# A change to a kernel

A Trainium2 kernel in Tile for eight cores. Each change is traced through the code before it is run; then its result is given, and at the end why.

## The inputs

From the reference program:

~~~python
kernel_name = 'mk_adaln_ffn_d1_seqx_r4_25146e'
~~~

The reference program's inputs, by name, type and shape, before any split over the cores:

~~~text
x: bfloat16 [2, 1024, 256]
fside_Bx1x1024x16_0: bfloat16 [2, 1, 256, 16]
cond_1024: bfloat16 [2, 256]
L0_cond_W: bfloat16 [256, 256]
L0_cond_fc_bias: bfloat16 [256]
L0_ffn_router_weight: bfloat16 [256, 16]
L0_ffn_gate_up_proj: bfloat16 [16, 256, 256]
L0_ffn_gate_up_proj_bias: bfloat16 [16, 256]
L0_ffn_down_proj: bfloat16 [16, 128, 256]
L0_ffn_down_proj_bias: bfloat16 [16, 256]
~~~

## The kernel

This version passes the check below.

~~~python
import concourse.bass as bass
import concourse.tile as tile
from concourse import mybir
from concourse.libnrt import PhysicalAddress, get_dma_mask_from_physical
from concourse.replica_groups import logical_to_physical_core_id
BF = mybir.dt.bfloat16
F32 = mybir.dt.float32
ACTF = mybir.ActivationFunctionType
OP = mybir.AluOpType
AX = mybir.AxisListType
ET = mybir.EngineType
E = 16
ALPHA = 1.702
LIMIT = 7.0
NEG = -3.0e38
def input_shard_spec():
    return {
        "x": ("core_a", ("core_b", "hbm"), None),
        "fside_Bx1x1024x16_0": ("core_a", None, None, None),
        "cond_1024": ("core_a", None),
    }
def kernel(tc, ins, outs):
    nc = tc.nc
    out = outs[0]
    x = ins["x"].rearrange("a t h -> (a t) h")
    fs = ins["fside_Bx1x1024x16_0"].rearrange("a b i r -> (a b i) r")
    cond = ins["cond_1024"]
    W = ins["L0_cond_W"]
    fcb = ins["L0_cond_fc_bias"]
    rw = ins["L0_ffn_router_weight"]
    gup = ins["L0_ffn_gate_up_proj"]
    gub = ins["L0_ffn_gate_up_proj_bias"]
    dwn = ins["L0_ffn_down_proj"]
    dwb = ins["L0_ffn_down_proj_bias"]
    with (
        tc.tile_pool(name="sb", bufs=1) as sb,
        tc.tile_pool(name="dr", bufs=1, space=bass.MemoryType.DRAM) as dr,
        tc.tile_pool(name="acc", bufs=1, space=bass.MemoryType.PSUM) as pacc,
        tc.tile_pool(name="misc", bufs=1, space=bass.MemoryType.PSUM) as pm,
        tc.tile_pool(name="gu", bufs=5, space=bass.MemoryType.PSUM) as pgu,
    ):
        x_sb = sb.tile([128, 2, 256], BF, name="x_sb")
        w_sb = sb.tile([128, 2, 256], BF, name="w_sb")
        f_sb = sb.tile([128, 2, 16], BF, name="f_sb")
        bias2 = sb.tile([2, 256], BF, name="bias2")
        ones2 = sb.tile([2, 256], BF, name="ones2")
        rw_sb = sb.tile([128, 2, 16], BF, name="rw_sb")
        gub_sb = sb.tile([16, 256], BF, name="gub_sb")
        dwb_sb = sb.tile([16, 256], BF, name="dwb_sb")
        ident = sb.tile([128, 128], BF, name="ident")
        identf = sb.tile([128, 128], F32, name="identf")
        gw = [sb.tile([128, 2, 2, 256], BF, name=f"gw{i}") for i in range(8)]
        dw = [sb.tile([128, 4, 256], BF, name=f"dw{i}") for i in range(4)]
        nc.sync.dma_start(out=x_sb[:], in_=x.rearrange("(p j) h -> p j h", j=2))
        nc.scalar.dma_start(out=w_sb[:], in_=W.rearrange("(p j) i -> p j i", j=2))
        nc.scalar.dma_start(out=f_sb[:], in_=fs.rearrange("(c p) r -> p c r", c=2))
        nc.sync.dma_start(out=bias2[0:1, :], in_=fcb[:].unsqueeze(0))
        nc.sync.dma_start(out=bias2[1:2, :], in_=cond[:, :])
        nc.scalar.dma_start(out=rw_sb[:], in_=rw.rearrange("(p j) e -> p j e", j=2))
        nc.scalar.dma_start(out=gub_sb[:], in_=gub[:, :])
        nc.scalar.dma_start(out=dwb_sb[:], in_=dwb[:, :])
        for i in range(8):
            nc.sync.dma_start(out=gw[i][:], in_=gup[2 * i:2 * i + 2].rearrange("e (p j) f -> p e j f", j=2))
        for i in range(4):
            nc.sync.dma_start(out=dw[i][:], in_=dwn[4 * i:4 * i + 4].rearrange("e p h -> p e h"))
        nc.scalar.preload_act_table(ACTF.Gelu)
        nc.gpsimd.memset(identf[:], 0.0)
        nc.gpsimd.affine_select(out=identf[:], in_=identf[:], compare_op=OP.not_equal, fill=1.0,
                                base=0, pattern=[[-1, 128]], channel_multiplier=1)
        nc.vector.tensor_copy(ident[:], identf[:])
        nc.vector.memset(ones2[:], 1.0)
        lgp = sb.tile([128, 2, 24], F32, name="lgp")
        vals = sb.tile([128, 2, 8], F32, name="vals")
        nc.vector.memset(lgp[:], NEG)
        nc.vector.memset(vals[:], NEG)
        ftp = pm.tile([16, 2, 128], BF, name="ftp", tag="m")
        for c in range(2):
            nc.tensor.transpose(ftp[:, c, :], f_sb[:, c, :], ident[:])
        ft = sb.tile([16, 256], BF, name="ft")
        fts = sb.tile([16, 256], BF, name="fts")
        nc.vector.tensor_copy(ft[:], ftp[:].rearrange("r c p -> r (c p)"))
        nc.vector.tensor_scalar(fts[:], ftp[:].rearrange("r c p -> r (c p)"), 1.0 / 4096.0, None, OP.mult)
        xtp = pm.tile([128, 2, 2, 128], BF, name="xtp", tag="m")
        xt = sb.tile([128, 2, 256], BF, name="xt")
        for c in range(2):
            for j in range(2):
                nc.tensor.transpose(xtp[:, c, j, :], x_sb[:, j, c * 128:(c + 1) * 128], ident[:])
        nc.scalar.copy(xt[:, 0, :], xtp[:, 0].rearrange("p j t -> p (j t)"))
        nc.vector.tensor_copy(xt[:, 1, :], xtp[:, 1].rearrange("p j t -> p (j t)"))
        weff = sb.tile([128, 2, 2, 128], BF, name="weff")
        wp = pm.tile([128, 2, 2, 128], F32, name="wp", tag="m")
        for c in range(2):
            for j in range(2):
                nc.tensor.matmul(wp[:, c, j, :], w_sb[:, j, c * 128:(c + 1) * 128], ident[:], start=True, stop=False)
                nc.tensor.matmul(wp[:, c, j, :], ft[:, c * 128:(c + 1) * 128],
                                 fts[:, j:256:2], start=False, stop=True)
        nc.vector.tensor_copy(weff[:, 0], wp[:, 0])
        nc.scalar.copy(weff[:, 1], wp[:, 1])
        ht = sb.tile([128, 2, 256], BF, name="ht")
        yp = pm.tile([128, 2, 256], F32, name="yp", tag="m")
        for j in range(2):
            nc.tensor.matmul(yp[:, j, :], bias2[:, j:256:2], ones2[:], start=True, stop=False)
            for c in range(2):
                nc.tensor.matmul(yp[:, j, :], weff[:, c, j, :], xt[:, c, :], start=False, stop=(c == 1))
            nc.scalar.activation(ht[:, j, :], yp[:, j, :], ACTF.Gelu)
        gbp = pm.tile([128, 2, 16], BF, name="gbp", tag="m")
        nc.tensor.transpose(gbp[:, 0, :], gub_sb[:, 0:256:2], ident[0:16, 0:16])
        nc.tensor.transpose(gbp[:, 1, :], gub_sb[:, 1:256:2], ident[0:16, 0:16])
        gb = sb.tile([128, 2, 16], F32, name="gb")
        nc.vector.tensor_copy(gb[:, 0, :], gbp[:, 0, :])
        nc.vector.tensor_scalar(gb[:, 1, :], gbp[:, 1, :], 1.0, None, OP.add)
        lp = pm.tile([128, 2, 16], F32, name="lp", tag="m")
        for t in range(2):
            for j in range(2):
                nc.tensor.matmul(lp[:, t, :], ht[:, j, t * 128:(t + 1) * 128], rw_sb[:, j, :],
                                 start=(j == 0), stop=(j == 1))
        nc.vector.tensor_copy(lgp[:, :, 0:16], lp[:])
        top = sb.tile([128, 2, 8], F32, name="top")
        rep = sb.tile([128, 2, 24], F32, name="rep")
        for t in range(2):
            nc.vector.max(top[:, t, :], lgp[:, t, 0:16])
        nc.vector.tensor_copy(vals[:, :, 0:2], top[:, :, 0:2])
        for t in range(2):
            nc.vector.match_replace(rep[:, t, :], vals[:, t, :], lgp[:, t, :], 3.0e38)
        msk = sb.tile([128, 2, 16], F32, name="msk")
        nc.vector.tensor_tensor(msk[:], rep[:, :, 0:16], lgp[:, :, 0:16], OP.not_equal)
        ms = sb.tile([128, 2], F32, name="ms")
        nc.vector.tensor_reduce(ms[:], top[:, :, 0:2], AX.X, OP.add)
        zz = sb.tile([128, 2, 16], F32, name="zz")
        nc.vector.scalar_tensor_tensor(zz[:], lgp[:, :, 0:16], 2.0, ms[:].unsqueeze(2).to_broadcast([128, 2, 16]),
                                       OP.mult, OP.subtract)
        th = sb.tile([128, 2, 16], F32, name="th")
        nc.scalar.activation(th[:], zz[:], ACTF.Tanh, scale=0.5)
        sc = sb.tile([128, 2, 16], F32, name="sc")
        nc.vector.scalar_tensor_tensor(sc[:], th[:], 1.0, msk[:], OP.add, OP.mult)
        stp = pm.tile([16, 2, 128], F32, name="stp", tag="m")
        for t in range(2):
            nc.tensor.transpose(stp[:, t, :], sc[:, t, :], identf[:])
        st = sb.tile([16, 256], BF, name="st")
        sta = sb.tile([16, 256], BF, name="sta")
        nc.vector.tensor_scalar(sta[:], stp[:].rearrange("e t p -> e (t p)"), 0.5 / ALPHA, None, OP.mult)
        nc.vector.tensor_scalar(st[:], stp[:].rearrange("e t p -> e (t p)"), 0.5, None, OP.mult)
        sdr = dr.tile([16, 256], BF, name="sdr")
        nc.sync.dma_start(out=sdr[:], in_=sta[:])
        sbc = sb.tile([128, 16, 256], BF, name="sbc")
        for q in range(4):
            nc.sync.dma_start(out=sbc[:, 4 * q:4 * q + 4, :].rearrange("p e t -> p (e t)"),
                              in_=sdr[4 * q:4 * q + 4, :].rearrange("e t -> (e t)").partition_broadcast(128))
        acc = [pacc.tile([128, 256], F32, name=f"accp{t}") for t in range(2)]
        gm = sb.tile([128, 16, 256], BF, name="gm")
        uu = sb.tile([128, 16, 256], BF, name="uu")
        ac = sb.tile([128, 16, 256], BF, name="ac")
        for t in range(2):
            nc.tensor.matmul(acc[t][:], ident[:], x_sb[:, t, :], start=True, stop=False)
        for q in range(8):
            for k in range(2):
                e = 2 * q + k
                gp = pgu.tile([128, 2, 256], F32, name="gp")
                for s in range(2):
                    for j in range(2):
                        nc.tensor.matmul(gp[:, s, :], gw[q][:, k, j, s:256:2], ht[:, j, :],
                                         start=(j == 0), stop=(j == 1))
                nc.vector.tensor_scalar(gm[:, e, :], gp[:, 0, :], gb[:, 0, e:e + 1], LIMIT, OP.add, OP.min)
                nc.scalar.activation(uu[:, e, :], gp[:, 1, :], ACTF.Identity, bias=gb[:, 1, e:e + 1])
            es = slice(2 * q, 2 * q + 2)
            nc.scalar.activation(gm[:, es, :], gm[:, es, :], ACTF.Silu, scale=ALPHA)
            nc.vector.tensor_scalar(uu[:, es, :], uu[:, es, :], 1.0 - LIMIT, 1.0 + LIMIT, OP.max, OP.min)
            nc.vector.tensor_tensor(uu[:, es, :], uu[:, es, :], gm[:, es, :], OP.mult)
            nc.gpsimd.tensor_tensor(ac[:, es, :], uu[:, es, :], sbc[:, es, :], OP.mult)
        res = sb.tile([128, 2, 256], BF, name="res")
        every = sb.tile([128, 8, 2, 256], BF, name="every")
        for t in range(2):
            nc.tensor.matmul(acc[t][:], st[:, t * 128:(t + 1) * 128], dwb_sb[:], start=False, stop=False)
            for e in range(16):
                nc.tensor.matmul(acc[t][:], ac[:, e, t * 128:(t + 1) * 128], dw[e // 4][:, e % 4, :],
                                 start=False, stop=(e == 15))
        nc.vector.tensor_copy(res[:, 0, :], acc[0][:])
        nc.scalar.copy(res[:, 1, :], acc[1][:])
        with tc.collective(replica_groups=[list(range(8))], shared_outs=[every[:]], sems=1) as cc:
            (recv,) = cc.sems
            for arm in tc.SwitchCoreId([ET.Pool, ET.SP]):
                r = arm.logical % 8
                base = arm.logical - r
                if r == 0:
                    cc.wait_entry_barrier(synchronizes=[every[:]])
                    tot = 0
                    for q in range(1, 8):
                        ph = logical_to_physical_core_id(base + q, arm.node_id_4)
                        tot += bin(get_dma_mask_from_physical(ph, arm.pa.phys)).count("1")
                    cc.wait_inc(recv, tot, acquire=[every[:]])
                    ov = out.rearrange("b (r p j) h -> p (b r) j h", p=128, j=2)
                    nc.sync.dma_start(out=ov[:, 0], in_=res[:])
                    nc.sync.dma_start(out=ov[:, 1:8], in_=every[:, 1:8])
                else:
                    tp = logical_to_physical_core_id(base, arm.node_id_4)
                    tpa = PhysicalAddress.from_phys(tp, node_id=arm.node_id_4)
                    cc.remote_dma(every[:, r], res[:], remote_sem=recv, pid=tpa.pnc, routing_id=tpa.rid,
                                  dma_engine_mask=get_dma_mask_from_physical(arm.pa.phys, tp))
~~~

## The check

Each version is built for the chip and then run in the instruction-level simulator with its race detector on. The run must end, and the outputs must be finite and agree with the reference within bounds. A version can fail by a data race, a semaphore race, a deadlock, NaN or inf, wrong values, a read of memory that it has not written, or a refusal by the build. The simulator fills memory that was never written with NaN and refuses most reads of bytes that still belong to an earlier tile. Tile gives a tile its slot at its first write; tiles of one tag take their slots in the order in which the code first writes them, while other ready work may be reordered; a deadlock over slots is found when the kernel is built.

## Change 1, to the kernel above

~~~diff
--- before.py
+++ after.py
@@ -1,3 +1,4 @@
+import math
 import concourse.bass as bass
 import concourse.tile as tile
 from concourse import mybir
@@ -32,12 +33,11 @@
     gub = ins["L0_ffn_gate_up_proj_bias"]
     dwn = ins["L0_ffn_down_proj"]
     dwb = ins["L0_ffn_down_proj_bias"]
+    C_SILU = LIMIT * ALPHA / (1.0 + math.exp(-LIMIT * ALPHA))
     with (
         tc.tile_pool(name="sb", bufs=1) as sb,
-        tc.tile_pool(name="dr", bufs=1, space=bass.MemoryType.DRAM) as dr,
         tc.tile_pool(name="acc", bufs=1, space=bass.MemoryType.PSUM) as pacc,
-        tc.tile_pool(name="misc", bufs=1, space=bass.MemoryType.PSUM) as pm,
-        tc.tile_pool(name="gu", bufs=5, space=bass.MemoryType.PSUM) as pgu,
+        tc.tile_pool(name="rot", bufs=6, space=bass.MemoryType.PSUM) as rot,
     ):
         x_sb = sb.tile([128, 2, 256], BF, name="x_sb")
         w_sb = sb.tile([128, 2, 256], BF, name="w_sb")
@@ -46,153 +46,188 @@
         ones2 = sb.tile([2, 256], BF, name="ones2")
         rw_sb = sb.tile([128, 2, 16], BF, name="rw_sb")
         gub_sb = sb.tile([16, 256], BF, name="gub_sb")
-        dwb_sb = sb.tile([16, 256], BF, name="dwb_sb")
+        dwb_sb = sb.tile([48, 256], BF, name="dwb_sb")
         ident = sb.tile([128, 128], BF, name="ident")
-        identf = sb.tile([128, 128], F32, name="identf")
         gw = [sb.tile([128, 2, 2, 256], BF, name=f"gw{i}") for i in range(8)]
         dw = [sb.tile([128, 4, 256], BF, name=f"dw{i}") for i in range(4)]
+        wz = sb.tile([128, 512], BF, name="wz")
+        nc.scalar.dma_start(out=f_sb[:], in_=fs.rearrange("(p c) r -> p c r", c=2))
         nc.sync.dma_start(out=x_sb[:], in_=x.rearrange("(p j) h -> p j h", j=2))
         nc.scalar.dma_start(out=w_sb[:], in_=W.rearrange("(p j) i -> p j i", j=2))
-        nc.scalar.dma_start(out=f_sb[:], in_=fs.rearrange("(c p) r -> p c r", c=2))
+        nc.scalar.preload_act_table(ACTF.Gelu)
         nc.sync.dma_start(out=bias2[0:1, :], in_=fcb[:].unsqueeze(0))
         nc.sync.dma_start(out=bias2[1:2, :], in_=cond[:, :])
-        nc.scalar.dma_start(out=rw_sb[:], in_=rw.rearrange("(p j) e -> p j e", j=2))
-        nc.scalar.dma_start(out=gub_sb[:], in_=gub[:, :])
-        nc.scalar.dma_start(out=dwb_sb[:], in_=dwb[:, :])
-        for i in range(8):
+        nc.sync.dma_start(out=gw[0][:], in_=gup[0:2].rearrange("e (p j) f -> p e j f", j=2))
+        nc.sync.dma_start(out=gub_sb[:], in_=gub[:, :])
+        nc.sync.dma_start(out=rw_sb[:], in_=rw.rearrange("(p j) e -> p j e", j=2))
+        for i in range(1, 8):
             nc.sync.dma_start(out=gw[i][:], in_=gup[2 * i:2 * i + 2].rearrange("e (p j) f -> p e j f", j=2))
-        for i in range(4):
-            nc.sync.dma_start(out=dw[i][:], in_=dwn[4 * i:4 * i + 4].rearrange("e p h -> p e h"))
-        nc.scalar.preload_act_table(ACTF.Gelu)
-        nc.gpsimd.memset(identf[:], 0.0)
-        nc.gpsimd.affine_select(out=identf[:], in_=identf[:], compare_op=OP.not_equal, fill=1.0,
+        nc.vector.memset(wz[:], 0.0)
+        nc.gpsimd.memset(ident[:], 0.0)
+        nc.gpsimd.affine_select(out=ident[:], in_=ident[:], compare_op=OP.not_equal, fill=1.0,
                                 base=0, pattern=[[-1, 128]], channel_multiplier=1)
-        nc.vector.tensor_copy(ident[:], identf[:])
+        nc.gpsimd.dma_start(out=dwb_sb[32:48, :], in_=dwb[:, :])
         nc.vector.memset(ones2[:], 1.0)
         lgp = sb.tile([128, 2, 24], F32, name="lgp")
         vals = sb.tile([128, 2, 8], F32, name="vals")
+        sc = sb.tile([128, 2, 48], BF, name="sc")
         nc.vector.memset(lgp[:], NEG)
         nc.vector.memset(vals[:], NEG)
-        ftp = pm.tile([16, 2, 128], BF, name="ftp", tag="m")
+        nc.vector.memset(sc[:], 0.0)
+        warm = rot.tile([128, 512], F32, name="warm", tag="r")
+        for i in range(6):
+            nc.tensor.matmul(warm[:], wz[:, 0:128], wz[:], start=True, stop=True)
+        ftp = rot.tile([16, 2, 128], BF, name="ftp", tag="r")
         for c in range(2):
             nc.tensor.transpose(ftp[:, c, :], f_sb[:, c, :], ident[:])
-        ft = sb.tile([16, 256], BF, name="ft")
-        fts = sb.tile([16, 256], BF, name="fts")
-        nc.vector.tensor_copy(ft[:], ftp[:].rearrange("r c p -> r (c p)"))
-        nc.vector.tensor_scalar(fts[:], ftp[:].rearrange("r c p -> r (c p)"), 1.0 / 4096.0, None, OP.mult)
-        xtp = pm.tile([128, 2, 2, 128], BF, name="xtp", tag="m")
+        ft = sb.tile([16, 2, 128], BF, name="ft")
+        nc.vector.tensor_scalar(ft[:], ftp[:], 1.0 / 64.0, None, OP.mult)
         xt = sb.tile([128, 2, 256], BF, name="xt")
         for c in range(2):
+            xtp = rot.tile([128, 2, 128], BF, name="xtp", tag="r")
             for j in range(2):
-                nc.tensor.transpose(xtp[:, c, j, :], x_sb[:, j, c * 128:(c + 1) * 128], ident[:])
-        nc.scalar.copy(xt[:, 0, :], xtp[:, 0].rearrange("p j t -> p (j t)"))
-        nc.vector.tensor_copy(xt[:, 1, :], xtp[:, 1].rearrange("p j t -> p (j t)"))
+                nc.tensor.transpose(xtp[:, j, :], x_sb[:, j, c:256:2], ident[:])
+            if c == 0:
+                nc.scalar.copy(xt[:, c, :], xtp[:].rearrange("p j t -> p (j t)"))
+            else:
+                nc.vector.tensor_copy(xt[:, c, :], xtp[:].rearrange("p j t -> p (j t)"))
         weff = sb.tile([128, 2, 2, 128], BF, name="weff")
-        wp = pm.tile([128, 2, 2, 128], F32, name="wp", tag="m")
         for c in range(2):
+            wp = rot.tile([128, 2, 128], F32, name="wp", tag="r")
             for j in range(2):
-                nc.tensor.matmul(wp[:, c, j, :], w_sb[:, j, c * 128:(c + 1) * 128], ident[:], start=True, stop=False)
-                nc.tensor.matmul(wp[:, c, j, :], ft[:, c * 128:(c + 1) * 128],
-                                 fts[:, j:256:2], start=False, stop=True)
-        nc.vector.tensor_copy(weff[:, 0], wp[:, 0])
-        nc.scalar.copy(weff[:, 1], wp[:, 1])
+                nc.tensor.matmul(wp[:, j, :], w_sb[:, j, c:256:2], ident[:], start=True, stop=False)
+                nc.tensor.matmul(wp[:, j, :], ft[:, c, :], ft[:, j, :], start=False, stop=True)
+            if c == 0:
+                nc.scalar.copy(weff[:, c], wp[:])
+            else:
+                nc.vector.tensor_copy(weff[:, c], wp[:])
         ht = sb.tile([128, 2, 256], BF, name="ht")
-        yp = pm.tile([128, 2, 256], F32, name="yp", tag="m")
         for j in range(2):
-            nc.tensor.matmul(yp[:, j, :], bias2[:, j:256:2], ones2[:], start=True, stop=False)
+            yp = rot.tile([128, 256], F32, name="yp", tag="r")
+            nc.tensor.matmul(yp[:], bias2[:, j:256:2], ones2[:], start=True, stop=False)
             for c in range(2):
-                nc.tensor.matmul(yp[:, j, :], weff[:, c, j, :], xt[:, c, :], start=False, stop=(c == 1))
-            nc.scalar.activation(ht[:, j, :], yp[:, j, :], ACTF.Gelu)
-        gbp = pm.tile([128, 2, 16], BF, name="gbp", tag="m")
+                nc.tensor.matmul(yp[:], weff[:, c, j, :], xt[:, c, :], start=False, stop=(c == 1))
+            nc.scalar.activation(ht[:, j, :], yp[:], ACTF.Gelu)
+        nc.scalar.preload_act_table(ACTF.Silu)
+        gbp = rot.tile([128, 2, 16], BF, name="gbp", tag="r")
         nc.tensor.transpose(gbp[:, 0, :], gub_sb[:, 0:256:2], ident[0:16, 0:16])
         nc.tensor.transpose(gbp[:, 1, :], gub_sb[:, 1:256:2], ident[0:16, 0:16])
         gb = sb.tile([128, 2, 16], F32, name="gb")
-        nc.vector.tensor_copy(gb[:, 0, :], gbp[:, 0, :])
+        nc.vector.tensor_scalar(gb[:, 0, :], gbp[:, 0, :], ALPHA, None, OP.mult)
         nc.vector.tensor_scalar(gb[:, 1, :], gbp[:, 1, :], 1.0, None, OP.add)
-        lp = pm.tile([128, 2, 16], F32, name="lp", tag="m")
+        acc = [pacc.tile([128, 256], F32, name=f"accp{t}") for t in range(2)]
+        sg = sb.tile([128, 16, 256], BF, name="sg")
+        uu = sb.tile([128, 16, 256], BF, name="uu")
+        ac = sb.tile([128, 16, 256], BF, name="ac")
+        sbc = sb.tile([128, 16, 256], BF, name="sbc")
+        def gu(e):
+            gp = rot.tile([128, 2, 256], F32, name="gp", tag="r")
+            q, k = divmod(e, 2)
+            for s in range(2):
+                for j in range(2):
+                    nc.tensor.matmul(gp[:, s, :], gw[q][:, k, j, s:256:2], ht[:, j, :],
+                                     start=(j == 0), stop=(j == 1))
+            return gp
+        def evac(e, gp):
+            nc.scalar.activation(sg[:, e, :], gp[:, 0, :], ACTF.Silu, bias=gb[:, 0, e:e + 1], scale=ALPHA)
+            if e % 2:
+                nc.scalar.activation(uu[:, e, :], gp[:, 1, :], ACTF.Identity, bias=gb[:, 1, e:e + 1])
+            else:
+                nc.vector.tensor_scalar(uu[:, e, :], gp[:, 1, :], gb[:, 1, e:e + 1], 1.0 + LIMIT, OP.add, OP.min)
+        def mul1(q):
+            es = slice(2 * q, 2 * q + 2)
+            nc.vector.tensor_scalar(uu[:, es, :], uu[:, es, :], 1.0 - LIMIT, 1.0 + LIMIT, OP.max, OP.min)
+            nc.vector.tensor_scalar(sg[:, es, :], sg[:, es, :], C_SILU, None, OP.min)
+            eng = nc.gpsimd if q in (0, 1, 2) else nc.vector
+            eng.tensor_tensor(uu[:, es, :], uu[:, es, :], sg[:, es, :], OP.mult)
+        def mul2(q):
+            es = slice(2 * q, 2 * q + 2)
+            eng = nc.gpsimd if q in (0, 2, 4, 6) else nc.vector
+            eng.tensor_tensor(ac[:, es, :], uu[:, es, :], sbc[:, es, :], OP.mult)
+        lp = rot.tile([128, 2, 16], F32, name="lp", tag="r")
         for t in range(2):
             for j in range(2):
                 nc.tensor.matmul(lp[:, t, :], ht[:, j, t * 128:(t + 1) * 128], rw_sb[:, j, :],
                                  start=(j == 0), stop=(j == 1))
-        nc.vector.tensor_copy(lgp[:, :, 0:16], lp[:])
+        gps = [gu(e) for e in range(4)]
         top = sb.tile([128, 2, 8], F32, name="top")
         rep = sb.tile([128, 2, 24], F32, name="rep")
+        msk = sb.tile([128, 2, 16], F32, name="msk")
+        mska = sb.tile([128, 2, 16], F32, name="mska")
+        mskb = sb.tile([128, 2, 16], F32, name="mskb")
+        ms = sb.tile([128, 2, 1], F32, name="ms")
+        zz = sb.tile([128, 2, 16], F32, name="zz")
+        th = sb.tile([128, 2, 16], F32, name="th")
+        nc.vector.tensor_copy(lgp[:, :, 0:16], lp[:])
         for t in range(2):
             nc.vector.max(top[:, t, :], lgp[:, t, 0:16])
         nc.vector.tensor_copy(vals[:, :, 0:2], top[:, :, 0:2])
+        nc.gpsimd.tensor_tensor(ms[:], top[:, :, 0:1], top[:, :, 1:2], OP.add)
         for t in range(2):
             nc.vector.match_replace(rep[:, t, :], vals[:, t, :], lgp[:, t, :], 3.0e38)
-        msk = sb.tile([128, 2, 16], F32, name="msk")
+            if t == 0:
+                nc.vector.scalar_tensor_tensor(zz[:], lgp[:, :, 0:16], 2.0, ms[:].to_broadcast([128, 2, 16]),
+                                               OP.mult, OP.subtract)
+                nc.scalar.activation(th[:], zz[:], ACTF.Tanh, scale=0.5)
         nc.vector.tensor_tensor(msk[:], rep[:, :, 0:16], lgp[:, :, 0:16], OP.not_equal)
-        ms = sb.tile([128, 2], F32, name="ms")
-        nc.vector.tensor_reduce(ms[:], top[:, :, 0:2], AX.X, OP.add)
-        zz = sb.tile([128, 2, 16], F32, name="zz")
-        nc.vector.scalar_tensor_tensor(zz[:], lgp[:, :, 0:16], 2.0, ms[:].unsqueeze(2).to_broadcast([128, 2, 16]),
-                                       OP.mult, OP.subtract)
-        th = sb.tile([128, 2, 16], F32, name="th")
-        nc.scalar.activation(th[:], zz[:], ACTF.Tanh, scale=0.5)
-        sc = sb.tile([128, 2, 16], F32, name="sc")
-        nc.vector.scalar_tensor_tensor(sc[:], th[:], 1.0, msk[:], OP.add, OP.mult)
-        stp = pm.tile([16, 2, 128], F32, name="stp", tag="m")
-        for t in range(2):
-            nc.tensor.transpose(stp[:, t, :], sc[:, t, :], identf[:])
-        st = sb.tile([16, 256], BF, name="st")
-        sta = sb.tile([16, 256], BF, name="sta")
-        nc.vector.tensor_scalar(sta[:], stp[:].rearrange("e t p -> e (t p)"), 0.5 / ALPHA, None, OP.mult)
-        nc.vector.tensor_scalar(st[:], stp[:].rearrange("e t p -> e (t p)"), 0.5, None, OP.mult)
-        sdr = dr.tile([16, 256], BF, name="sdr")
-        nc.sync.dma_start(out=sdr[:], in_=sta[:])
-        sbc = sb.tile([128, 16, 256], BF, name="sbc")
-        for q in range(4):
-            nc.sync.dma_start(out=sbc[:, 4 * q:4 * q + 4, :].rearrange("p e t -> p (e t)"),
-                              in_=sdr[4 * q:4 * q + 4, :].rearrange("e t -> (e t)").partition_broadcast(128))
-        acc = [pacc.tile([128, 256], F32, name=f"accp{t}") for t in range(2)]
-        gm = sb.tile([128, 16, 256], BF, name="gm")
-        uu = sb.tile([128, 16, 256], BF, name="uu")
-        ac = sb.tile([128, 16, 256], BF, name="ac")
+        nc.vector.tensor_scalar(mska[:], msk[:], 0.5 / ALPHA, None, OP.mult)
+        nc.gpsimd.tensor_scalar(mskb[:], msk[:], 0.5, None, OP.mult)
+        nc.vector.scalar_tensor_tensor(sc[:, :, 0:16], th[:], 1.0, mska[:], OP.add, OP.mult)
+        nc.vector.scalar_tensor_tensor(sc[:, :, 32:48], th[:], 1.0, mskb[:], OP.add, OP.mult)
+        stp = rot.tile([48, 2, 128], BF, name="stp", tag="r")
+        for t in range(2):
+            nc.tensor.transpose(stp[:, t, :], sc[:, t, :], ident[:])
+        st = sb.tile([48, 256], BF, name="st")
+        nc.vector.tensor_copy(st[:], stp[:].rearrange("e t p -> e (t p)"))
+        for h in range(2):
+            nc.sync.dma_start(out=sbc[:, 8 * h:8 * h + 8, :].rearrange("p e t -> e p t"),
+                              in_=st[8 * h:8 * h + 8, :].unsqueeze(1).to_broadcast([8, 128, 256]))
+            for i in range(2 * h, 2 * h + 2):
+                nc.sync.dma_start(out=dw[i][:], in_=dwn[4 * i:4 * i + 4].rearrange("e p h -> p e h"))
+        for e in range(4):
+            evac(e, gps[e])
+            if e % 2:
+                mul1(e // 2)
         for t in range(2):
             nc.tensor.matmul(acc[t][:], ident[:], x_sb[:, t, :], start=True, stop=False)
-        for q in range(8):
-            for k in range(2):
-                e = 2 * q + k
-                gp = pgu.tile([128, 2, 256], F32, name="gp")
-                for s in range(2):
-                    for j in range(2):
-                        nc.tensor.matmul(gp[:, s, :], gw[q][:, k, j, s:256:2], ht[:, j, :],
-                                         start=(j == 0), stop=(j == 1))
-                nc.vector.tensor_scalar(gm[:, e, :], gp[:, 0, :], gb[:, 0, e:e + 1], LIMIT, OP.add, OP.min)
-                nc.scalar.activation(uu[:, e, :], gp[:, 1, :], ACTF.Identity, bias=gb[:, 1, e:e + 1])
-            es = slice(2 * q, 2 * q + 2)
-            nc.scalar.activation(gm[:, es, :], gm[:, es, :], ACTF.Silu, scale=ALPHA)
-            nc.vector.tensor_scalar(uu[:, es, :], uu[:, es, :], 1.0 - LIMIT, 1.0 + LIMIT, OP.max, OP.min)
-            nc.vector.tensor_tensor(uu[:, es, :], uu[:, es, :], gm[:, es, :], OP.mult)
-            nc.gpsimd.tensor_tensor(ac[:, es, :], uu[:, es, :], sbc[:, es, :], OP.mult)
-        res = sb.tile([128, 2, 256], BF, name="res")
-        every = sb.tile([128, 8, 2, 256], BF, name="every")
-        for t in range(2):
-            nc.tensor.matmul(acc[t][:], st[:, t * 128:(t + 1) * 128], dwb_sb[:], start=False, stop=False)
+        for e in range(4, 16):
+            evac(e, gu(e))
+            if e % 2:
+                mul1(e // 2)
+            if e % 2 and e >= 9:
+                mul2((e - 9) // 2)
+        for q in range(4, 8):
+            mul2(q)
+        res = [sb.tile([128, 256], BF, name=f"res{t}") for t in range(2)]
+        every = [sb.tile([128, 8, 256], BF, name=f"every{t}") for t in range(2)]
+        for t in range(2):
+            nc.tensor.matmul(acc[t][:], st[32:48, t * 128:(t + 1) * 128], dwb_sb[32:48, :], start=False, stop=False)
             for e in range(16):
                 nc.tensor.matmul(acc[t][:], ac[:, e, t * 128:(t + 1) * 128], dw[e // 4][:, e % 4, :],
                                  start=False, stop=(e == 15))
-        nc.vector.tensor_copy(res[:, 0, :], acc[0][:])
-        nc.scalar.copy(res[:, 1, :], acc[1][:])
-        with tc.collective(replica_groups=[list(range(8))], shared_outs=[every[:]], sems=1) as cc:
-            (recv,) = cc.sems
+            if t == 0:
+                nc.vector.tensor_copy(res[t][:], acc[t][:])
+            else:
+                nc.scalar.copy(res[t][:], acc[t][:])
+        with tc.collective(replica_groups=[list(range(8))], shared_outs=[every[0][:], every[1][:]], sems=2) as cc:
+            recv = cc.sems
             for arm in tc.SwitchCoreId([ET.Pool, ET.SP]):
                 r = arm.logical % 8
                 base = arm.logical - r
                 if r == 0:
-                    cc.wait_entry_barrier(synchronizes=[every[:]])
+                    cc.wait_entry_barrier(synchronizes=[every[0][:], every[1][:]])
                     tot = 0
                     for q in range(1, 8):
                         ph = logical_to_physical_core_id(base + q, arm.node_id_4)
                         tot += bin(get_dma_mask_from_physical(ph, arm.pa.phys)).count("1")
-                    cc.wait_inc(recv, tot, acquire=[every[:]])
                     ov = out.rearrange("b (r p j) h -> p (b r) j h", p=128, j=2)
-                    nc.sync.dma_start(out=ov[:, 0], in_=res[:])
-                    nc.sync.dma_start(out=ov[:, 1:8], in_=every[:, 1:8])
+                    for t in range(2):
+                        cc.wait_inc(recv[t], tot, acquire=[every[t][:]])
+                        nc.sync.dma_start(out=ov[:, 0, t], in_=res[t][:])
+                        nc.sync.dma_start(out=ov[:, 1:8, t], in_=every[t][:, 1:8])
                 else:
                     tp = logical_to_physical_core_id(base, arm.node_id_4)
                     tpa = PhysicalAddress.from_phys(tp, node_id=arm.node_id_4)
-                    cc.remote_dma(every[:, r], res[:], remote_sem=recv, pid=tpa.pnc, routing_id=tpa.rid,
-                                  dma_engine_mask=get_dma_mask_from_physical(arm.pa.phys, tp))
+                    for t in range(2):
+                        cc.remote_dma(every[t][:, r], res[t][:], remote_sem=recv[t], pid=tpa.pnc,
+                                      routing_id=tpa.rid, dma_engine_mask=get_dma_mask_from_physical(arm.pa.phys, tp))
~~~

### Trace

1. Hunks in diff order.
 - `import math` and `C_SILU` are added.
 - Pools `dr`, `misc` and `gu` go; `rot` with six PSUM slots (tag "r") arrives.
 - `dwb_sb` becomes [48,256]; `identf` goes; `wz` is new.
 - Loads are reordered. `f_sb` takes rows "(p c)" and `dwb` lands on partitions 32–47.
 - `ident` is built directly in bf16; `sc` becomes bf16 [128,2,48] and is zeroed.
 - `warm` matmuls are added; `ft`, `xt`, `weff` and `yp` use even/odd columns and per-c or per-j tiles.
 - Gate arithmetic moves the clamp after Silu, with gb times ALPHA.
 - The router splits `msk` into `mska` and `mskb`, with one bf16 transpose `stp` of 48 rows.
 - The DRAM bounce for `sbc` becomes an SBUF-to-SBUF DMA.
 - Four `gp` tiles are written ahead; `mul1` and `mul2` split work between GpSimd and VectorE.
 - `res` and `every` become two tiles each, with two semaphores.

2. PSUM space. `accp0` and `accp1` take two banks and `rot` takes six, eight in all. The largest rot tiles, `warm` [128,512] F32 and `gp` [128,2,256] F32, are exactly 2 KiB, and the pool fits.

3. Could the six slots deadlock? First-write order is warm, ftp, xtp0, xtp1, wp0, wp1, yp0, yp1, gbp, lp, gp0–gp3, stp, gp4 onwards. When stp is first written, the six preceding tiles are gbp, lp, gp0–gp3. gbp is freed by the two `gb` writes, which need only gbp. gp4 takes lp's slot, freed by `tensor_copy(lgp[:, :, 0:16], lp[:])`. gp5 needs stp's slot, freed by the `st` copy, which waits on the stp transposes, and those come earlier on TensorE. gp6 needs gp0, freed by `evac(0)`, which needs only gp0 and `gb`. For gp15 the slot comes from an earlier gp, whose evac is earlier. `warm` has no reader, so its release waits only on its matmuls. No cycle remains.

4. Are the permutations consistent? `f_sb[p,c]` is f row 2p+c, so `ft[:, c, m]` is f[2m+c]/64. For c=1, j=0, `wp[m,0,n]` is W[2n, 2m+1] plus f[2m+1]·f[2n]/4096. `xt[m,1,j*128+t]` is x[2t+j, 2m+1]. Contracting over m and c covers input 2m+c once. `bias2[:, j:256:2]` gives output 2n+j, as `weff[:, c, j, :]` does. The old 1/4096 equals (1/64)², and both scalings are powers of two. The mapping agrees.

5. Accumulation groups. In `wp`, j=0 starts and ends before j=1 starts, so clearing the bank's bits harms nothing. `gp` does s=0 fully, then s=1. `lp` does t=0, then t=1. The `acc[t]` tiles have their own banks and one start each, at the identity matmul.

6. Gate arithmetic. Old: silu(α·min(g+b,7)). New: `min(silu(αg+αb), C_SILU)`, with C_SILU = 11.914·sigmoid(11.914). Silu is below C_SILU for every argument under 11.914 and increases above it, so the two are equal. `gb[:, 0]` carries ALPHA. On the up side an even e clamps at 8 in evac and again in mul1; an odd e goes through Identity, and mul1 clamps both ends. Values hold.

7. Router. `ms` is the sum of the two top values; [128,2,1] broadcasts to [128,2,16]. `zz` needs only `lgp` and `ms`, so its place inside the match_replace loop is harmless. `sc[:, :, 0:16]` is (th+1)·msk·0.5/α and `32:48` is (th+1)·0.5·msk; columns 16–31 hold the memset's zero. No NaN enters the transpose.

8. `stp` is bf16 from bf16 input: 128 columns per t, unit step, even count. The Trainium skill's PSUM page says such pairs land at their own addresses. `st` rows 0–15 are the α form and rows 32–47 the plain form.

9. Bias matmul: `st[32:48, ...]` with `dwb_sb[32:48, :]`, K=16. Both start at partition 32, a legal row tile. Do different row tiles collide in `acc[t]`'s bank? Its neighbours are K=128 matmuls that use row group 1 too, so they are not disjoint row tiles running concurrently. The PSUM page's measured collision is between row tiles of one tiling mode, and only one such small tile writes here. `dwb_sb[0:32]` is unwritten but never read.

10. The new `sbc` DMA. Destination: `sbc[:, 8*h:8*h+8, :].rearrange("p e t -> e p t")`, flat steps [256,8],[4096,128],[1,256]. Source: [8,128,256] with step 0 in the middle. By shape, element (e,p,t) receives st[e,t], which is the intended broadcast. Can a destination have its partition as the second dimension? The Trainium skill's DMA page warns that an SBUF-side pattern whose non-leading dimension steps partitions mis-addresses on the chip, and that neuron-cc rejects the plain transposed form; a destination walked through a shape register is exempt. The printed lines do not show how this DMA is lowered, nor whether the simulator reads the pattern flat. Read flat, h=0 writes experts 0–7 on all 128 partitions and h=1 experts 8–15, each element once. This is the one serious doubt, and it stays open.

11. Consumers of `sbc`. `mul2(0)` first runs after e=9 and reads experts 0–1; `mul2(3)` runs after e=15; `mul2(4)` to `mul2(7)` follow. All are after the DMAs in program order, so Tile orders the reads. `mul1(q)` precedes `mul2(q)` for every q. `ac` is complete for 16 experts before the down matmuls, and `dw[0..3]` are all loaded by the interleaved loop.

12. Engine legality. GpSimd compute operands (`top`, `ms`, `msk`, `mskb`, `uu`, `sg`, `sbc`, `ac`, `ident`) are all in SBUF. VectorE pairs all start at partition 0. Each VectorE operation has at most one PSUM input. ACT and VectorE both read gp's bank for an even e, and Tile serializes same-bank pairs. `wz` is memset before `warm` reads it.

13. Collective. Each sender makes two remote DMAs, `every[t][:, r]` with `recv[t]`. The receiver waits `tot` per semaphore, where `tot` counts seven senders once, which matches one DMA per sender per semaphore. The entry barrier covers both tiles. `ov[:, 1:8, t]` is [128,7,256], the shape of `every[t][:, 1:8]`. Slot 0 of `every` is neither written nor read. No increment of one semaphore can satisfy the other's wait.

14. Weighing. Slots, arithmetic, accumulation and semaphores close. The riskiest new access is the partition-second destination of `sbc`. A refusal by the build would come first, wrong values second. Taken as flat indices, `sbc[:, 8 * h:8 * h + 8, :].rearrange("p e t -> e p t")` covers exactly the bytes that `mul2` reads, so a pass is expected, with a sizeable share left for a refusal.

Verdict before the run: it passes the check (chance of passing: 62 in 100).

### Result

The version was refused by the build.

~~~text
ValueError: I-264: neuron-cc cannot compile the DMA traced at kernel.py:202. Its destination access pattern on sbc_211 is [[256, 8], [4096, 128], [1, 256]] ([step, count] in elements, after Bass reshaped it to match the other side), starting at element 0. Dim 0 has a step of 256, but dim 0 on SB visits partitions, which are 4096 elements apart in this tensor. To stay inside one partition, make that partition dim 0 with a count of 1 and put the steps in later dims, for example tile[p : p + 1, :].rearrange("o (a b) -> o a b", b=...). To visit several partitions, step a multiple of 4096 elements, or issue one DMA for each step of dim 0.
~~~

## Trying a fix

Step 10 left this open: dim 0 of `[[256, 8], [4096, 128], [1, 256]]` steps experts by 256, while partitions of `sbc` lie 4096 apart in dim 1. Partitions must lead; a DRAM tile makes the broadcast legal, in the form the passing kernel used.

~~~diff
--- before.py
+++ after.py
@@ -37,4 +37,5 @@
     with (
         tc.tile_pool(name="sb", bufs=1) as sb,
+        tc.tile_pool(name="dr", bufs=1, space=bass.MemoryType.DRAM) as dr,
         tc.tile_pool(name="acc", bufs=1, space=bass.MemoryType.PSUM) as pacc,
         tc.tile_pool(name="rot", bufs=6, space=bass.MemoryType.PSUM) as rot,
@@ -180,7 +181,9 @@
         st = sb.tile([48, 256], BF, name="st")
         nc.vector.tensor_copy(st[:], stp[:].rearrange("e t p -> e (t p)"))
+        sdr = dr.tile([16, 256], BF, name="sdr")
+        nc.sync.dma_start(out=sdr[:], in_=st[0:16, :])
         for h in range(2):
-            nc.sync.dma_start(out=sbc[:, 8 * h:8 * h + 8, :].rearrange("p e t -> e p t"),
-                              in_=st[8 * h:8 * h + 8, :].unsqueeze(1).to_broadcast([8, 128, 256]))
+            nc.sync.dma_start(out=sbc[:, 8 * h:8 * h + 8, :].rearrange("p e t -> p (e t)"),
+                              in_=sdr[8 * h:8 * h + 8, :].rearrange("e t -> (e t)").partition_broadcast(128))
             for i in range(2 * h, 2 * h + 2):
                 nc.sync.dma_start(out=dw[i][:], in_=dwn[4 * i:4 * i + 4].rearrange("e p h -> p e h"))
~~~

Both sides become 128 by 2048 elements, with the partitions of `sbc` leading. `st[0:16, :]` holds the rows scaled by 0.5/ALPHA, and Tile orders the write of `sdr` before its two reads. The DRAM pool takes no PSUM bank, so the total stays eight. What remains is a fault that the refusal hid, perhaps in the bias matmul at partition 32 or in the two-semaphore collective; neither shows one in the code. Chance of passing: 86 in 100.

The patched version passed the check.

The pass confirms the cause and shows that no fault which this check finds hid behind the refusal; the patched version was not run on a chip. The patch cures the fault: the SBUF destination now leads with its partitions. It gives up the direct SBUF-to-SBUF broadcast and brings back the DRAM tile, with one more transfer ahead of the two broadcasts; the two halves and the interleaved `dw` loads stay.

## Why change 1 failed

The deciding rule comes from the message and the Trainium skill's DMA page: on an SBUF side the partition is taken from dim 0 alone, so a list of the right elements in another dimension order is still illegal. Before the change the destination was viewed as "p (e t)", which left the partitions in front, and the repetition over partitions was made on the DRAM source by `partition_broadcast(128)`.

On a chip. The build refuses this version, so no program exists and nothing reaches a chip.

The trace in hindsight. Step 10 found the right line and its exact steps, and cited the rejection of the plain transposed form. It left the doubt open because "how this DMA is lowered" was not shown, and step 14 forecast a pass from "Taken as flat indices". Nothing supports a flat reading: the page gives dim 0 as the partition, and the only exemption named is a destination walked through a shape register, which no printed line sets up. Comparing 256 with the row of 16 × 256 elements would have turned the forecast to a refusal.

Step 9's conclusion held, though part of it is inference. The measured row-tile collision is between tiles of one tiling mode; it does not cover a small tile beside full-array matmuls, so their safety is an inference. The patched version keeps that matmul, and the check accepted it.

Step 3 miscounts two slots. Counting six first writes back, `gp5` comes after `gp0`, `gp6` after `gp1`, and it is `gp9` that comes after `stp`; but Tile takes slots from a free pool, so which one each tile gets need not follow this count. The conclusion that no cycle remains still holds: `evac(0)` and `evac(1)` wait for no later tile of the tag, the `st` copy waits for none either, and the patched version keeps the same order of first writes.

To carry over. When a DMA's SBUF side is rearranged so that another axis comes before the partitions, write out its [step, count] list and compare dim 0's step with the tensor's elements per partition; if dim 0 has a count above 1 and a step that is not a multiple of that, expect a refusal, even when the flat indices cover the right elements.
